# A change to a kernel

A Trainium2 kernel in raw Bass. Each change is traced through the code before it is run; then its result is given, and at the end why.

## The inputs

The reference program's inputs, by name, type and shape:

~~~text
x: float32 [64, 64, 512]
itok_B_0_7: int32 [64]
itok_B_0_6: int32 [64]
L0_cond_weights: float32 [8, 64, 64]
L0_ffn_w_gate_up: float32 [4096, 512]
L0_ffn_w_proj: float32 [512, 2048]
L1_cond_W: float32 [512, 512]
L1_cond_A: float32 [8, 16, 512]
L1_cond_Bm: float32 [8, 512, 16]
L1_cond_scalings: float32 [8]
L1_ffn_router_w: float32 [4096, 512]
L1_ffn_router_b: float32 [4096]
L1_ffn_expert_w: float32 [8, 512, 512]
L1_ffn_expert_b: float32 [8, 512]
~~~

## The kernel

This version passes the check below. Parts that the changes do not touch are left out, as marked.

~~~python
from contextlib import ExitStack
import concourse.bass as bass
from concourse import mybir
F32 = mybir.dt.float32
F32R = mybir.dt.float32r
BF16 = mybir.dt.bfloat16
I32 = mybir.dt.int32
U16 = mybir.dt.uint16
ALU = mybir.AluOpType
ACT = mybir.ActivationFunctionType
AX = mybir.AxisListType
P = 128
D = 512
DC = D // P
NB_SAMPLES = 64
C = 64
T = NB_SAMPLES * C
BLK = 512
SUB = BLK // P
NBLK = T // BLK
SPB = BLK // C
HID = 4 * D
HC = HID // P
GROUP = 64
E = 8
RANK = 16
NT = T // P
PT = 8
KT = 12
KD = 2
EPS = 1.1920928955078125e-07
SCALE_FLOOR = 1.0011717677116394e-08
UW = 2 * D
UNITS = [u for j in range(HC) for u in ([("up", j), ("down", j // 2)] if j % 2 == 0 else [("up", j)])]
NU = len(UNITS)
def units_of(j):
    return [k for k, u in enumerate(UNITS) if u == ("up", j) or (j % 2 == 0 and u == ("down", j // 2))]
FRONT_AT = {1: ("t0",), 2: ("t1",), 3: ("xa",), 5: ("h0",), 7: ("h1",)}
RING = 6
AHEAD = 2
GU_ORDER = []
FIRST = ["q0", "q1", "q2", "mix0@0", "mix1@0", "mix0@1", "mix1@1"]
for _j in range(HC):
    FIRST.append(f"gu{_j}@0")
    GU_ORDER.append((0, _j))
    if _j + 2 < HC:
        FIRST += [f"q{k}" for k in units_of(_j + 2)]
    if _j >= AHEAD:
        FIRST.append(f"gu{_j - AHEAD}@1")
        GU_ORDER.append((1, _j - AHEAD))
SECOND = ["ss"] + [f"gu{_j}" for _j in range(HC - AHEAD, HC)] + ["t0", "t1", "xa", "h0", "h1"]
GU_ORDER += [(1, _j) for _j in range(HC - AHEAD, HC)]
REST = ["mix0", "mix1", "ss"]
for _j in range(HC):
    REST.append(f"gu{_j}")
    REST += FRONT_AT.get(_j, ())
TAIL = ["ss", "t0", "t1", "xa", "h0", "h1"]
KEPT = list(range(HC - RING, HC - 1))
SECOND_ORDER = KEPT + list(range(HC - RING)) + [HC - 1]
def second_slot(p):
    if p == HC - 1:
        return (HC - 1) % RING
    return KEPT[p % len(KEPT)] % RING
def use(i, name):
    if isinstance(i, int):
        if i < 2 and f"{name}@{i}" in FIRST:
            n = FIRST.index(f"{name}@{i}")
        elif i == 0:
            n = FIRST.index(name)
        elif i == 1:
            n = len(FIRST) + SECOND.index(name)
        elif i == NBLK:
            n = len(FIRST) + len(SECOND) + (NBLK - 2) * len(REST) + TAIL.index(name)
        else:
            n = len(FIRST) + len(SECOND) + (i - 2) * len(REST) + REST.index(name)
        return n, n
    base = len(FIRST) + len(SECOND) - 2 * len(REST) + REST.index(name)
    return i * len(REST) + base, base
def gu_count(i, j):
    return GU_ORDER.index((i, j)) if isinstance(i, int) and i < 2 else i * HC + j
def first_block(i):
    return isinstance(i, int) and i == 0
assert len(REST) % 2 == 0 and len(FIRST) % 2 == 0 and len(SECOND) % 2 == 0
def build(nc, x, idx7, idx6, cond_w, w_ffn, WcT, AT, Bt, scal, rwT, rb, ewT, eb, out):
    h_dram = nc.dram_tensor("h_scratch", (NT, P, DC, 2, P), F32, kind="Internal").ap()
    lead_dram = nc.dram_tensor("lead_scratch", (NT, P, D), F32, kind="Internal").ap()
    code_dram = nc.dram_tensor("code_scratch", (NT, P, 2 * D), BF16, kind="Internal").ap()
    hid_dram = nc.dram_tensor("hid_scratch", (HC - RING, P, BLK), F32, kind="Internal").ap()
    x1_dram = nc.dram_tensor("x1_scratch", (T, D), F32, kind="Internal").ap()
    root = ExitStack()
    with root:
        def sb(name, shape, dt, ctx=root):
            return ctx.enter_context(nc.sbuf_tensor(name, shape, dt))
        def pb(name, shape, ctx=root, dt=F32):
            return ctx.enter_context(nc.psum_tensor(name, shape, dt))
        def sem(name):
            return root.enter_context(nc.semaphore(name))
# ... lines 98 to 102 left out
        py = ExitStack()
# ... lines 104 to 107 left out
        wc_lo = sb("wc_lo", [P, DC, D], F32R, pa)
        a_hi = sb("a_hi", [P, DC, P], F32R, pa)
        a_lo = sb("a_lo", [P, DC, P], F32R, pa)
        b_hi = sb("b_hi", [P, D], F32R, pa)
        b_lo = sb("b_lo", [P, D], F32R, pa)
# ... lines 113 to 116 left out
        hid1 = sb("hid1", [P, RING, BLK], F32, pa)
# ... lines 118 to 120 left out
        hid = sb("hid", [P, 2, BLK], F32, pa)
# ... lines 122 to 136 left out
        q_raw = sb("q_raw", [P, 3, UW], F32, pq)
# ... lines 138 to 160 left out
        HO = D // 2
# ... lines 162 to 174 left out
        L = sb("L", [P, 2, E, HO], F32, p2)
# ... lines 176 to 198 left out
        raw_small = sem("raw_small")
# ... lines 200 to 203 left out
        ident_ready = sem("ident_ready")
        w_hi_ready = sem("w_hi_ready")
        w_lo_ready = sem("w_lo_ready")
# ... lines 207 to 214 left out
        qraw_in = [sem(f"qraw_in{b}") for b in range(3)]
# ... lines 216 to 233 left out
        w_done = sem("w_done")
# ... lines 235 to 263 left out
        A_USES = len(FIRST) + len(SECOND) + (NBLK - 2) * len(REST) + len(TAIL)
        def l1_use(l, name):
            return use(l + 1, name)
        def act_halves(i, k):
            if isinstance(i, int) and i == 0:
                return k
            return 2 + (i - 1) * 6 + k
        def l1_halves(l, k):
            if isinstance(l, int) and l == NBLK - 1:
                return 2 + (NBLK - 1) * 6 + k
            return act_halves(l + 1, 2 + k)
        XB = x.rearrange("(i s p) t -> i p s t", s=SUB, p=P)
        X1B = x1_dram.rearrange("(i s p) t -> i p s t", s=SUB, p=P)
        HB = h_dram.rearrange("(i s) p c v k -> i c v p s k", s=SUB)
        HT = h_dram.rearrange("n p c v k -> n p (c v k)")
        OT = out.rearrange("(n p) d -> n p d", p=P)
        X1T = x1_dram.rearrange("(n p) d -> n p d", p=P)
        RWT = rwT.rearrange("(c p) (e o) -> e p c o", p=P, o=D)
        EWT = ewT.rearrange("(c p) (e o) -> e p c o", p=P, o=D)
        def one(ap, i):
            if isinstance(i, int):
                return ap[i]
            names = " ".join("abcdef"[:len(ap.shape) - 1])
            return ap[bass.ds(i, 1)].rearrange(f"z {names} -> (z a) {names[2:]}"
                                               .replace("(z a)", "(z a)"))
        @block.sync
        def _(sp):
            def gather_mix(i, w, done):
                for q in range(SPB):
                    v = sp.value_load(subject_i[0:1, bass.ds(i * SPB + q, 1)], min_val=0, max_val=E - 1)
                    r = (q % 2) * C
                    sp.dma_start(w[r:r + C, q // 2, r:r + C],
                                 cond_w[bass.ds(v * C, C), :]).then_inc(done, 16)
            def load_h(n, u):
                sp.dma_start(hb[:, u, :, :, :].bitcast(F32).rearrange("p c v k -> p (c v k)"), one(HT, n)).then_inc(hb_in[u], 16)
            def keep_hid(j):
                sp.wait_ge(drained, use(1, f"gu{j}")[0] + 1)
                sp.dma_start(hid_dram[j], hid1[:, j % RING, :]).then_inc(hid1_out[j % RING], 16)
            def fetch_hid(r):
                p = len(KEPT) + r
                sp.wait_ge(hid1_out[r % RING], 16 * (r // RING + 1))
                sp.wait_ge(lo_ready, HC + r + 1)
                sp.wait_ge(sq_ready, HC + r + 1)
                sp.dma_start(hid1[:, second_slot(p), :], hid_dram[r]).then_inc(hid1_in[second_slot(p)], 16)
            sp.dma_start(subject_i[:, :], idx7).then_inc(subject_in, 16)
            sp.dma_start(hid[:, 0, :].rearrange("p (c n) -> p c n", c=DC),
                         AT.rearrange("(c p) n -> p c n", p=P)).then_inc(raw_small, 16)
            sp.dma_start(hid[:, 1, :], Bt).then_inc(raw_small, 16)
            sp.wait_ge(dconst, 2)
            sp.wait_ge(subject_in, 16)
            gather_mix(0, mixw, mixw_in)
            sp.dma_start(x_res[:, :, :], one(XB, 1)).then_inc(xmix1_in, 16)
            gather_mix(1, mixw1, mixw1_in)
            sp.dma_start(idx_i[:, :], idx6).then_inc(small_in, 16)
            sp.dma_start(scal_sb[:, :], scal).then_inc(small_in, 16)
            for k in range(3, NU):
                sp.wait_ge(q_in, 2 * (k - 2))
                sp.dma_start(q_raw[:, k % 3, :], w_ffn[k]).then_inc(qraw_in[k % 3], 16)
                if k == 5:
                    sp.wait_ge(drained, use(1, "mix1")[0] + 1)
                    sp.dma_start(x_mix[:, :, :], WcT.rearrange("(c p) n -> p c n", p=P)).then_inc(raw_small, 16)
                    sp.dma_start(x_res[:, :, :], one(XB, 0)).then_inc(xres_in, 16)
                for j in range(HC - RING):
                    if k == units_of(j + RING)[0]:
                        keep_hid(j)
            for r in range(3):
                fetch_hid(r)
            sp.wait_ge(w_lo_ready, 3)
            sp.dma_start(x_mix[:, :, :], one(XB, 2)).then_inc(xmix_in, 16)
            gather_mix(2, mixw, mixw_in)
            for r in range(3, HC - RING):
                fetch_hid(r)
            with sp.Fori(3, NBLK) as i:
                mixed = sp.snap(use(i - 1, "mix1")[0] + 1)
                sp.wait_ge(drained, mixed)
                sp.dma_start(x_mix[:, :, :], one(XB, i)).then_inc(xmix_in, 16)
# ... lines 340 to 351 left out
            def spill(n, u):
                sp.dma_start(one(lead_dram, n), lead[:, u, :]).then_inc(spilled, 16)
                sp.dma_start(one(code_dram, n), slot_code[:, u, :, :].bitcast(BF16).rearrange("p a n -> p (a n)")).then_inc(spilled, 16)
            def load_choices(n, u):
                sp.dma_start(lead_in[:, u, :], one(lead_dram, n)).then_inc(spill_in[u], 16)
                sp.dma_start(code_in[:, u, :, :].rearrange("p a n -> p (a n)"), one(code_dram, n)).then_inc(spill_in[u], 16)
# ... lines 358 to 389 left out
            def ahead(n, u, wait):
                sp.wait_ge(bias_step, wait)
                sp.dma_start(xin[:, u, :], one(X1T, n + 2)).then_inc(x1_in[u], 16)
            def ahead_choices(n, u, wait):
                sp.wait_ge(summed, wait)
                load_choices(n + 3, 1 - u)
# ... lines 396 to 408 left out
        def _(pool):
            nc.gpsimd.iota(adapter_i[:, :], pattern=[[0, 1]], base=0, channel_multiplier=1).then_inc(consts, 1)
            nc.gpsimd.memset(ident[:, :], 0.0).then_inc(ident_ready, 1)
            pool.wait_ge(ident_ready, 1)
            nc.gpsimd.affine_select(out=ident[:, :], in_=ident[:, :], compare_op=ALU.not_equal, fill=1.0,
                                    base=0, pattern=[[-1, P]], channel_multiplier=1).then_inc(ident_ready, 1)
            nc.gpsimd.memset(minus_half[:, :], -0.5).then_inc(ident_ready, 1)
            pool.wait_ge(ident_ready, 3)
            def power(i):
                pool.wait_ge(drained, use(i + 1, "ss")[0] + 1)
                if not (isinstance(i, int) and i == 0):
                    pool.wait_ge(x1_ready, i * SUB)
                nc.gpsimd.tensor_tensor(inv[:, :], var[:, :], minus_half[:, :], ALU.pow).then_inc(inv_ready, 1)
            power(0)
            with pool.Fori(1, NBLK - 1) as i:
                power(i)
            power(NBLK - 1)
        @block.scalar
        def _(act):
            def small_weights():
                act.wait_ge(raw_small, 32)
                nc.scalar.activation(a_hi[:, :, :], hid[:, 0, :].rearrange("p (c n) -> p c n", c=DC), ACT.Copy).then_inc(w_hi_ready, 1)
                nc.scalar.activation(b_hi[:, :], hid[:, 1, :], ACT.Copy).then_inc(w_hi_ready, 1)
            def linear_weights():
                act.wait_ge(raw_small, 48)
                act.wait_ge(filled, use(1, f"gu{HC - 1}")[0] + 1)
                nc.scalar.activation(wc_hi[:, :, :], x_mix[:, :, :], ACT.Copy).then_inc(w_hi_ready, 1)
            def mix(i):
                y = y1_hi if isinstance(i, int) and i == 1 else y_hi
                for u in range(2):
                    n, s = use(i, f"mix{u}")
                    act.wait_ge(filled, n + 1)
                    nc.scalar.activation(y[:, 2 * u:2 * u + 2, :], slot[s % 2][:, :, :], ACT.Copy)\
                        .then_inc(act_half, 1)
            def quant_in(k):
                act.wait_ge(qraw_in[k % 3], 16 * (k // 3 + 1))
                if k >= 3:
                    act.wait_ge(q_done, k - 2)
                nc.scalar.activation(q_mag[:, k % 3, :], q_raw[:, k % 3, :], ACT.Abs).then_inc(q_in, 1)
                nc.scalar.activation(q_sign[:, k % 3, :], q_raw[:, k % 3, :], ACT.Sign).then_inc(q_in, 1)
            def quant_out(k):
                act.wait_ge(q_done, k + 1)
                what, j = UNITS[k]
                if what == "up":
                    nc.scalar.activation(wgu[:, :, 2 * j * P:(2 * j + 2) * P],
                                         q_res[:, k % 2, :].rearrange("p (c k) -> p c k", c=DC), ACT.Copy).then_inc(w_done, 1)
                else:
                    nc.scalar.activation(wpj[:, 2 * j:2 * j + 2, :],
                                         q_res[:, k % 2, :].rearrange("p (c k) -> p c k", c=2), ACT.Copy).then_inc(w_done, 1)
            def silu(i, j):
                n, s = use(i, f"gu{j}")
                act.wait_ge(filled, n + 1)
                if isinstance(i, int) and i < 2:
                    k = gu_count(i, j)
                    if k >= 2:
                        act.wait_ge(drained, use(GU_ORDER[k - 2][0], f"gu{GU_ORDER[k - 2][1]}")[0] + 1)
                else:
                    k = j
                    act.wait_ge(drained, (use(i, f"gu{j - 2}")[0] if j >= 2 else use(i, "mix0")[0]) + 1)
                nc.scalar.activation(gate[:, k % 2, :], slot[s % 2][:, 0, :], ACT.Silu).then_inc(gate_ready, 1)
            def high_and_square(i, j, h):
                if not (first_block(i) and j < 2):
                    act.wait_ge(proj_done, i * HC + (j - 1))
                nc.scalar.activation(hid_hi[:, j % 2, :], h, ACT.Copy).then_inc(hi_ready, 1)
                if not (first_block(i) and j == 0):
                    act.wait_ge(ss_ready, i * HC + j)
                nc.scalar.activation(sq[:, :], h, ACT.Square).then_inc(sq_ready, 1)
            def hidden(i, j):
                act.wait_ge(drained, use(i, f"gu{j}")[0] + 1)
                high_and_square(i, j, hid[:, j % 2, :])
            def second_hidden(p):
                j = SECOND_ORDER[p]
                if j in KEPT or j == HC - 1:
                    act.wait_ge(drained, use(1, f"gu{j}")[0] + 1)
                else:
                    act.wait_ge(hid1_in[second_slot(p)], 16 * (j // len(KEPT) + 1))
                high_and_square(1, p, hid1[:, second_slot(p), :])
            def turn(l, u):
                n, s = l1_use(l, f"t{u}")
                act.wait_ge(filled, n + 1)
                nc.scalar.activation(x1t_hi[:, 2 * u:2 * u + 2, :], slot[s % 2][:, :, :], ACT.Copy).then_inc(act_half, 1)
                if u == 1 and not (isinstance(l, int) and l == NBLK - 1):
                    act.wait_ge(x1_stored, (l + 1) * 16)
                    act.dma_start(x_res[:, :, :], one(XB, l + 1)).then_inc(xres_in, 16)
            def adapt(l):
                act.wait_ge(xa_masked, l + 1)
                nc.scalar.activation(xa_hi[:, :], xa[:, :], ACT.Copy).then_inc(xa_hi_ready, 1)
            def copy_h(l, u):
                n, s = l1_use(l, f"h{u}")
                act.wait_ge(filled, n + 1)
                if u == 1:
                    act.wait_ge(h_stored, l * 128 + 64)
                nc.scalar.activation(ht[:, :, 0, :], slot[s % 2][:, :, :], ACT.Copy).then_inc(act_half, 1)
            def send_h(l, u):
                n, s = l1_use(l, f"h{u}")
                act.wait_ge(drained, n + 1)
                for b in range(2):
                    for v in range(2):
                        dst = HB[l, 2 * u + b, v] if isinstance(l, int) else \
                            HB[bass.ds(l, 1), 2 * u + b, v].rearrange("z p s k -> (z p) s k")
                        act.dma_start(dst, ht[:, b, v, :].bitcast(F32).rearrange("p (s k) -> p s k", k=P))\
                            .then_inc(h_stored, 16)
            def store_h(l, u):
                copy_h(l, u)
                send_h(l, u)
            def store_x1(i):
                act.wait_ge(x1_ready, (i + 1) * SUB)
                act.dma_start(one(X1B, i), x_res[:, :, :]).then_inc(x1_stored, 16)
            for k in range(3):
                act.dma_start(q_raw[:, k % 3, :], w_ffn[k]).then_inc(qraw_in[k % 3], 16)
            act.dma_start(x_mix[:, :, :], one(XB, 0)).then_inc(xmix_in, 16)
            for k in range(3):
                quant_in(k)
            mix(0)
            quant_out(0)
            mix(1)
            small_weights()
            quant_in(3)
            for j in range(HC):
                if j == 0:
                    quant_out(1)
                silu(0, j)
                for k in units_of(j + 1):
                    quant_out(k)
                hidden(0, j)
                for k in units_of(j + 2):
                    if k + 1 < NU and k + 1 > 3:
                        quant_in(k + 1)
                if j >= AHEAD:
                    silu(1, j - AHEAD)
            second_hidden(0)
            for j in range(HC - AHEAD, HC):
                silu(1, j)
            linear_weights()
            store_x1(0)
            for p in range(1, HC):
                second_hidden(p)
                if p in (2, 3):
                    turn(0, p - 2)
                if p == 5:
                    adapt(0)
# ... lines 550 to 554 left out
            with act.Fori(2, NBLK) as i:
                mix(i)
                for j in range(HC):
                    silu(i, j)
# ... lines 559 to 570 left out
            def split_router(e):
                act.wait_ge(rraw_in[e], 16)
                nc.scalar.activation(rw_hi[:, e, :, :], rraw[:, e, :, :], ACT.Copy).then_inc(rhi, 1)
            act.wait_ge(proj_done, NBLK * HC)
            split_router(0)
# ... lines 576 to 591 left out
            def seed(s, b):
                nc.scalar.activation(plane[b][:, :, :], bias_sb[:, s, 2 * b:2 * b + 2, :], ACT.Copy).then_inc(seeded, 1)
            def evacuate(n, s, planes=range(4)):
                for b in planes:
                    act.wait_ge(plane_filled, n * PT + (4 * s + b + 1))
                    nc.scalar.activation(L[:, s, 2 * b:2 * b + 2, :], plane[b][:, :, :], ACT.Copy).then_inc(evac, 1)
                    if not (isinstance(n, int) and n == NT - 1 and s == 1):
                        act.wait_ge(evac, n * PT + (4 * s + b + 1))
                        seed(1 - s, b)
            def stand(n, s):
                act.wait_ge(tour, n * (2 * KT) + (s + 1) * KT)
                if not isinstance(n, int) or n * 2 + s > 1:
                    act.wait_ge(code_done, n * 2 + (s - 1))
                flat = L[:, s, :, :].rearrange("p e n -> p (e n)")
                nc.scalar.activation(sgn[:, s, :], flat, ACT.Sign).then_inc(signs, 1)
                act.wait_ge(signs, n * 4 + (2 * s + 1))
                nc.scalar.activation(sgn[:, s, :], sgn[:, s, :], ACT.Relu, scale=255.0, bias=one_col[:, :]).then_inc(signs, 1)
            def router(n, u):
                evacuate(n, 0)
                if not (isinstance(n, int) and n == 0):
                    stand(n - 1, 1)
                evacuate(n, 1)
                stand(n, 0)
            def weigh(n, u, trip):
                act.wait_ge(spill_in[u], trip * 32 + 32)
                if not (isinstance(n, int) and n < 2):
                    act.wait_ge(summed, n * E - E)
                nc.scalar.activation(wts[:, u, 0, :], lead_in[:, u, :], ACT.Sigmoid).then_inc(w_ready, 1)
                nc.scalar.activation(wts[:, u, 1, :], lead_in[:, u, :], ACT.Sigmoid, scale=-1.0).then_inc(w_ready, 1)
# ... lines 621 to 637 left out
            def split_expert(e):
                act.wait_ge(eraw_in[e], 16)
                nc.scalar.activation(ew_hi[:, e, :, :], eraw[:, e, :, :], ACT.Copy).then_inc(ehi, 1)
            evacuate(NT - 1, 0)
            stand(NT - 2, 1)
# ... lines 643 to 654 left out
            def store(n, u):
                act.wait_ge(exp_step, n * E + E)
                act.dma_start(one(OT, n), res[:, u, :]).then_inc(out_done[u], 16)
            def load_h(n, u):
                act.dma_start(hb[:, u, :, :, :].bitcast(F32).rearrange("p c v k -> p (c v k)"), one(HT, n)).then_inc(hb_in[u], 16)
# ... lines 660 to 666 left out
        @block.vector
        def _(dve):
            nc.vector.memset(mixw[:, :, :], 0.0).then_inc(dconst, 1)
            nc.vector.memset(mixw1[:, :, :], 0.0).then_inc(dconst, 1)
            nc.vector.memset(ones_col[:, :], 1.0).then_inc(dconst, 1)
            nc.vector.memset(group_mean[:, :], 0.0).then_inc(dconst, 1)
            dve.wait_ge(dconst, 4)
            for g in range(P // GROUP):
                o = slice(g * GROUP, (g + 1) * GROUP)
                nc.vector.memset(group_mean[o, o], 1.0 / GROUP).then_inc(dconst, 1)
            def small_weights():
                dve.wait_ge(w_hi_ready, 2)
                nc.vector.tensor_tensor(a_lo[:, :, :], hid[:, 0, :].rearrange("p (c n) -> p c n", c=DC),
                                        a_hi[:, :, :].bitcast(F32), ALU.subtract).then_inc(w_lo_ready, 1)
                nc.vector.tensor_tensor(b_lo[:, :], hid[:, 1, :], b_hi[:, :].bitcast(F32), ALU.subtract).then_inc(w_lo_ready, 1)
                dve.wait_ge(small_in, 32)
                dve.wait_ge(consts, 1)
                nc.vector.tensor_scalar(adapter_i[:, :], adapter_i[:, :], 4, None, ALU.logical_shift_right).then_inc(lm, 1)
                nc.vector.tensor_copy(lmask[:, :], idx_i[:, :]).then_inc(lm, 1)
                dve.wait_ge(lm, 2)
                nc.vector.tensor_copy(adapter_f[:, :], adapter_i[:, :]).then_inc(lm, 1)
                dve.wait_ge(lm, 3)
                nc.vector.tensor_scalar(lmask[:, :], lmask[:, :], adapter_f[:, 0:1], scal_sb[:, 0:1],
                                        ALU.is_equal, ALU.mult).then_inc(lm, 1)
            def linear_weights():
                dve.wait_ge(w_hi_ready, 3)
                nc.vector.tensor_tensor(wc_lo[:, :, :], x_mix[:, :, :], wc_hi[:, :, :].bitcast(F32), ALU.subtract).then_inc(w_lo_ready, 1)
            def mix(i):
                hi, lo = (y1_hi, y1_lo) if isinstance(i, int) and i == 1 else (y_hi, y_lo)
                for u in range(2):
                    n, s = use(i, f"mix{u}")
                    dve.wait_ge(act_half, act_halves(i, u) + 1)
                    nc.vector.tensor_tensor(lo[:, 2 * u:2 * u + 2, :], slot[s % 2][:, :, :],
                                            hi[:, 2 * u:2 * u + 2, :].bitcast(F32), ALU.subtract).then_inc(drained, 1)
            def quant(k):
                n, s = use(0, f"q{k}")
                dve.wait_ge(filled, n + 1)
                mag, sign, res_k = q_mag[:, k % 3, :], q_sign[:, k % 3, :], q_res[:, k % 2, :]
                nc.vector.tensor_scalar(q_scale[:, :], slot[s % 2][:, :, :].rearrange("p a n -> p (a n)"),
                                        SCALE_FLOOR, None, ALU.max).then_inc(drained, 1)
                dve.wait_ge(drained, n + 1)
                nc.vector.tensor_tensor(q_gap[:, :], q_scale[:, :], mag, ALU.subtract).then_inc(q_step, 1)
                if k >= 2:
                    dve.wait_ge(w_done, k - 1)
                dve.wait_ge(q_step, 4 * k + 1)
                nc.vector.tensor_tensor(res_k, q_gap[:, :], mag, ALU.add).then_inc(q_step, 1)
                nc.vector.tensor_tensor(q_gap[:, :], q_gap[:, :], mag, ALU.is_lt).then_inc(q_step, 1)
                dve.wait_ge(q_step, 4 * k + 3)
                nc.vector.tensor_tensor(res_k, res_k, q_gap[:, :], ALU.mult).then_inc(q_step, 1)
                dve.wait_ge(q_step, 4 * k + 4)
                dve.wait_ge(q_in, 2 * k + 2)
                nc.vector.tensor_tensor(res_k, res_k, sign, ALU.mult).then_inc(q_done, 1)
            def product(i, j):
                n, s = use(i, f"gu{j}")
                dve.wait_ge(gate_ready, gu_count(i, j) + 1)
                if not (first_block(i) and j < 2):
                    dve.wait_ge(sq_ready, i * HC + (j - 1))
                    dve.wait_ge(lo_ready, i * HC + (j - 1))
                elif j == 0:
                    dve.wait_ge(w_lo_ready, 2)
                g = gu_count(i, j) % 2 if isinstance(i, int) else j % 2
                nc.vector.tensor_tensor(hid[:, j % 2, :], gate[:, g, :], slot[s % 2][:, 1, :], ALU.mult).then_inc(drained, 1)
            def second_product(j):
                n, s = use(1, f"gu{j}")
                dve.wait_ge(gate_ready, gu_count(1, j) + 1)
                if j >= RING:
                    dve.wait_ge(hid1_out[j % RING], 16 * (j // RING))
                nc.vector.tensor_tensor(hid1[:, j % RING, :], gate[:, gu_count(1, j) % 2, :], slot[s % 2][:, 1, :],
                                        ALU.mult).then_inc(drained, 1)
            def low_and_squares(i, j, h):
                dve.wait_ge(hi_ready, i * HC + (j + 1))
                if not (first_block(i) and j < 2):
                    dve.wait_ge(proj_done, i * HC + (j - 1))
                nc.vector.tensor_tensor(hid_lo[:, j % 2, :], h, hid_hi[:, j % 2, :].bitcast(F32),
                                        ALU.subtract).then_inc(lo_ready, 1)
                dve.wait_ge(sq_ready, i * HC + (j + 1))
                if j == 0:
                    if not first_block(i):
                        dve.wait_ge(filled, use(i, "ss")[0] + 1)
                    nc.vector.tensor_copy(sumsq[:, :], sq[:, :]).then_inc(ss_ready, 1)
                else:
                    dve.wait_ge(ss_ready, i * HC + j)
                    nc.vector.tensor_tensor(sumsq[:, :], sumsq[:, :], sq[:, :], ALU.add).then_inc(ss_ready, 1)
            def hidden(i, j):
                product(i, j)
                low_and_squares(i, j, hid[:, j % 2, :])
            def second_hidden(p):
                low_and_squares(1, p, hid1[:, second_slot(p), :])
            def finish(i):
                n, s = use(i + 1, "ss")
                dve.wait_ge(filled, n + 1)
                dve.wait_ge(proj_done, (i + 1) * HC)
                if not (isinstance(i, int) and i == 0):
                    dve.wait_ge(inv_ready, i)
                nc.vector.tensor_scalar(var[:, :], slot[s % 2][:, 0, 0:SUB], 1.0 / HID, EPS, ALU.mult, ALU.add).then_inc(drained, 1)
                dve.wait_ge(inv_ready, i + 1)
                dve.wait_ge(xres_in, 16 * (i + 1))
                for k in range(SUB):
                    nc.vector.scalar_tensor_tensor(x_res[:, k, :], pj[k][:, :], inv[:, k:k + 1], x_res[:, k, :],
                                                   ALU.mult, ALU.add).then_inc(x1_ready, 1)
            def turn(l, u):
                n, s = l1_use(l, f"t{u}")
                dve.wait_ge(act_half, l1_halves(l, u) + 1)
                nc.vector.tensor_tensor(x1t_lo[:, 2 * u:2 * u + 2, :], slot[s % 2][:, :, :],
                                        x1t_hi[:, 2 * u:2 * u + 2, :].bitcast(F32), ALU.subtract).then_inc(drained, 1)
            def adapt(l):
                n, s = l1_use(l, "xa")
                dve.wait_ge(filled, n + 1)
                if isinstance(l, int):
                    m = lmask[:, l * SPB:(l + 1) * SPB]
                else:
                    m = lmask[:, bass.ds(l * SPB, SPB)]
                nc.vector.tensor_tensor(xa[:, :].rearrange("p (b c) -> p b c", c=C),
                                        slot[s % 2][:, 0, :].rearrange("p (b c) -> p b c", c=C),
                                        m.unsqueeze(2).to_broadcast([P, SPB, C]), ALU.mult).then_inc(xa_masked, 1)
                dve.wait_ge(xa_hi_ready, l + 1)
                nc.vector.tensor_tensor(xa_lo[:, :], xa[:, :], xa_hi[:, :].bitcast(F32), ALU.subtract).then_inc(drained, 1)
            def split_h(l, u):
                n, s = l1_use(l, f"h{u}")
                dve.wait_ge(act_half, l1_halves(l, 2 + u) + 1)
                nc.vector.tensor_tensor(ht[:, :, 1, :], slot[s % 2][:, :, :], ht[:, :, 0, :].bitcast(F32),
                                        ALU.subtract).then_inc(drained, 1)
            for k in range(3):
                quant(k)
            mix(0)
            mix(1)
            small_weights()
            for j in range(HC):
                product(0, j)
                units = units_of(j + 2)
                if units:
                    quant(units[0])
                low_and_squares(0, j, hid[:, j % 2, :])
                for k in units[1:]:
                    quant(k)
                if j >= AHEAD:
                    second_product(j - AHEAD)
            finish(0)
            for j in range(HC - AHEAD, HC):
                second_product(j)
            second_hidden(0)
            linear_weights()
            for p in range(1, HC):
                second_hidden(p)
                if p in (2, 3):
                    turn(0, p - 2)
                if p == 5:
                    adapt(0)
# ... lines 815 to 818 left out
            with dve.Fori(2, NBLK) as i:
                mix(i)
                finish(i - 1)
                for j in range(HC):
# ... lines 823 to 831 left out
            def split_router(e):
                dve.wait_ge(rhi, e + 1)
                nc.vector.tensor_tensor(rw_lo[:, e, :, :], rraw[:, e, :, :], rw_hi[:, e, :, :].bitcast(F32),
                                        ALU.subtract).then_inc(rlo, 1)
            finish(NBLK - 1)
            turn(NBLK - 1, 0)
# ... lines 838 to 852 left out
            FIELD = 0x7F800000
            FOLD = 0x7B80
            def highest(chosen):
                nc.vector.tensor_scalar(digits[:, 0, :].bitcast(I32), chosen.bitcast(I32), FIELD, None,
                                        ALU.bitwise_and).then_inc(dec, 1)
            def others(chosen):
                tt(digits[:, 1, :], chosen, digits[:, 0, :], ALU.subtract).then_inc(dec, 1)
            def keep(u, s):
                upper = digits[:, :, :].bitcast(U16).rearrange("p a (n b) -> p a n b", b=2)[:, :, :, 1]
                nc.vector.tensor_scalar(slot_code[:, u, :, s * HO:(s + 1) * HO], upper, FOLD, None,
                                        ALU.bitwise_and).then_inc(code_read, 1)
            def half(n, s, u, decode=True):
                cnt = [0]
                def step(ins):
                    ins.then_inc(tour, 1)
                    cnt[0] += 1
                def after(k):
                    dve.wait_ge(tour, n * (2 * KT) + (s * KT + k))
# ... lines 871 to 874 left out
                def before(k):
                    return n * (2 * KD) + ((s - 1) * KD + k)
# ... lines 877 to 903 left out
                if s == 0 and not (isinstance(n, int) and n < 2):
                    dve.wait_ge(spilled, n * 32 - 32)
                tt(lead[:, u, s * HO:(s + 1) * HO], m1[:, :], m2[:, :], ALU.subtract).then_inc(lead_ready, 1)
                if decode:
                    if s == 1 and not (isinstance(n, int) and n < 2):
# ... lines 909 to 912 left out
            def decode_last():
                k = (2 * NT - 1) * KD
                dve.wait_ge(code_done, 2 * NT)
                highest(code[1][:, 0, :])
                dve.wait_ge(dec, k + 1)
                others(code[1][:, 0, :])
                dve.wait_ge(dec, k + 2)
                keep(1, 1)
            def router(n, u):
                half(n, 0, u)
                half(n, 1, u)
            def total(n, e, k):
                if e == 0:
                    dve.wait_ge(w_ready, n * 2 + 2)
                if not (isinstance(n, int) and n == 0 and e == 0):
                    dve.wait_ge(summed, n * E + e)
                nc.vector.scalar_tensor_tensor(
                    lead_in[:, k % 2, :].bitcast(BF16).rearrange("p (a n) -> p a n", a=2), code_in[:, k % 2, :, :], float(2 ** (E - e)), wts[:, k % 2, :, :],
                    ALU.is_equal, ALU.mult, accum_out=c_ring[:, k, e:e + 1]).then_inc(summed, 1)
# ... lines 932 to 945 left out
            def split_expert(e):
                dve.wait_ge(ehi, e + 1)
                nc.vector.tensor_tensor(ew_lo[:, e, :, :], eraw[:, e, :, :], ew_hi[:, e, :, :].bitcast(F32),
                                        ALU.subtract).then_inc(elo, 1)
            for e in range(3):
                split_expert(e)
# ... lines 952 to 957 left out
            def bias(n, e, k, trip):
                u = k % 2
                if e == 0:
                    dve.wait_ge(x1_in[u], trip * 16)
                    dve.wait_ge(summed, n * E + E)
                else:
                    dve.wait_ge(bias_step, n * E + e)
                nc.vector.scalar_tensor_tensor(acc[:, u, :], eb_sb[:, e, :], c_ring[:, k, e:e + 1],
                                               (xin if e == 0 else acc)[:, u, :], ALU.mult, ALU.add).then_inc(bias_step, 1)
            def expert(n, e, k, trip):
                u = k % 2
                if e == 0:
                    dve.wait_ge(bias_step, n * E + E)
                else:
                    dve.wait_ge(exp_step, n * E + e)
                dve.wait_ge(ex_filled, n * E + (e + 1))
                if e == E - 1 and not (isinstance(n, int) and n < 2):
                    dve.wait_ge(out_done[u], trip * 16)
                nc.vector.scalar_tensor_tensor((res if e == E - 1 else acc)[:, u, :], ex[e][:, :], c_ring[:, k, e:e + 1],
                                               acc[:, u, :], ALU.mult, ALU.add).then_inc(exp_step, 1)
            def tile(n, k, pair):
                for e in range(E):
                    expert(n, e, k, pair)
                    if not isinstance(n, int) or n + 2 < NT:
                        total(n + 2, e, (k + 2) % 4)
                    if not isinstance(n, int) or n + 1 < NT:
                        bias(n + 1, e, (k + 1) % 4, pair + 1 + k % 2)
# ... lines 985 to 995 left out
        def _(pe):
            mm = nc.tensor.matmul
            def take(n):
                if not (isinstance(n, int) and n < 2):
                    pe.wait_ge(drained, n - 1)
            def mix(i):
                second = isinstance(i, int) and i == 1
                if second:
                    pe.wait_ge(xmix1_in, 16)
                    pe.wait_ge(mixw1_in, 16 * SPB)
                else:
                    pe.wait_ge(xmix_in, 16 if first_block(i) else i * 16)
                    pe.wait_ge(mixw_in, 16 * SPB if first_block(i) else i * (16 * SPB))
                data, w = (x_res, mixw1) if second else (x_mix, mixw)
                for u in range(2):
                    n, s = use(i, f"mix{u}")
                    take(n)
                    for b in range(2):
                        c = 2 * u + b
                        for k in range(SUB):
                            last = mm(slot[s % 2][:, b, k * P:(k + 1) * P], data[:, k, c * P:(c + 1) * P], w[:, k, :],
                                      start=True, stop=True)
                    last.then_inc(filled, 1)
            def quant(k):
                n, s = use(0, f"q{k}")
                take(n)
                pe.wait_ge(q_in, 2 * k + 1)
                for b in range(2):
                    last = mm(slot[s % 2][:, b, :], group_mean[:, :], q_mag[:, k % 3, b * D:(b + 1) * D], start=True, stop=True)
                last.then_inc(filled, 1)
            def gu(i, j):
                n, s = use(i, f"gu{j}")
                take(n)
                if j == 0:
                    pe.wait_ge(drained, use(i, "mix1")[0] + 1)
                if first_block(i):
                    pe.wait_ge(w_done, units_of(j)[-1] + 1)
                hi, lo = (y1_hi, y1_lo) if isinstance(i, int) and i == 1 else (y_hi, y_lo)
                for g in range(2):
                    r = 2 * j + g
                    for c in range(DC):
                        for v, y in enumerate((hi, lo)):
                            last = mm(slot[s % 2][:, g, :], wgu[:, c, r * P:(r + 1) * P], y[:, c, :],
                                      start=(c == 0 and v == 0), stop=(c == DC - 1 and v == 1))
                last.then_inc(filled, 1)
            def proj(i, j, w=None):
                w = j if w is None else w
                pe.wait_ge(lo_ready, i * HC + (j + 1))
                if j == 0 and not first_block(i):
                    pe.wait_ge(x1_ready, i * SUB)
                for k in range(SUB):
                    for v, h in enumerate((hid_hi, hid_lo)):
                        last = mm(pj[k][:, :], h[:, j % 2, k * P:(k + 1) * P], wpj[:, w, :],
                                  start=(j == 0 and v == 0), stop=(j == HC - 1 and v == 1))
                last.then_inc(proj_done, 1)
            def squares(i):
                n, s = use(i + 1, "ss")
                take(n)
                pe.wait_ge(ss_ready, (i + 1) * HC)
                for k in range(SUB):
                    last = mm(slot[s % 2][:, 0, k:k + 1], sumsq[:, k * P:(k + 1) * P], ones_col[:, :], start=True, stop=True)
                last.then_inc(filled, 1)
            def turn(l, u):
                pe.wait_ge(x1_ready, (l + 1) * SUB)
                n, s = l1_use(l, f"t{u}")
                take(n)
                for b in range(2):
                    c = 2 * u + b
                    for k in range(SUB):
                        last = nc.tensor.transpose(slot[s % 2][:, b, k * P:(k + 1) * P],
                                                   x_res[:, k, c * P:(c + 1) * P], ident[:, :])
                last.then_inc(filled, 1)
            def adapt(l):
                n, s = l1_use(l, "xa")
                take(n)
                pe.wait_ge(drained, l1_use(l, "t1")[0] + 1)
                prods = [(w, y, c) for c in range(DC) for w, y in ((a_hi, x1t_hi), (a_hi, x1t_lo), (a_lo, x1t_hi))]
                for q, (w, y, c) in enumerate(prods):
                    last = mm(slot[s % 2][:, 0, :], w[:, c, :], y[:, c, :], start=(q == 0), stop=(q == len(prods) - 1))
                last.then_inc(filled, 1)
            def linear(l, u):
                n, s = l1_use(l, f"h{u}")
                take(n)
                for b in range(2):
                    o = slice((2 * u + b) * P, (2 * u + b + 1) * P)
                    q = 0
                    for c in range(DC):
                        for w, y in ((wc_hi, x1t_hi), (wc_hi, x1t_lo), (wc_lo, x1t_hi)):
                            mm(slot[s % 2][:, b, :], w[:, c, o], y[:, c, :], start=(q == 0), stop=False)
                            q += 1
                    if u == 0 and b == 0:
                        pe.wait_ge(drained, l1_use(l, "xa")[0] + 1)
                    mm(slot[s % 2][:, b, :], b_hi[:, o], xa_hi[:, :], start=False, stop=False)
                    mm(slot[s % 2][:, b, :], b_hi[:, o], xa_lo[:, :], start=False, stop=False)
                    last = mm(slot[s % 2][:, b, :], b_lo[:, o], xa_hi[:, :], start=False, stop=True)
                last.then_inc(filled, 1)
            pe.wait_ge(dconst, 4 + P // GROUP)
            for k in range(3):
                quant(k)
            mix(0)
            mix(1)
            pe.wait_ge(ident_ready, 2)
            for j in range(HC):
                gu(0, j)
                for k in units_of(j + 2):
                    quant(k)
                if j >= AHEAD:
                    gu(1, j - AHEAD)
                if j >= 1:
                    proj(0, j - 1)
            proj(0, HC - 1)
            squares(0)
            for j in range(HC - AHEAD, HC):
                gu(1, j)
            for p in range(HC - 1):
                proj(1, p, SECOND_ORDER[p])
                if p in (1, 2):
                    turn(0, p - 1)
                if p == 4:
                    adapt(0)
                if p == 6:
                    linear(0, 0)
                if p == 9:
                    linear(0, 1)
            with pe.Fori(2, NBLK) as i:
                mix(i)
                proj(i - 1, HC - 1)
                squares(i - 1)
# ... lines 1124 to 1144 left out
            def codes(n, s):
                pe.wait_ge(signs, n * 4 + (2 * s + 2))
                if not (isinstance(n, int) and n == 0):
                    pe.wait_ge(code_read, n * 2 + (s - 1))
                for e in range(E):
                    last = mm(code[s][:, 0, :], pow_id[:, e, :], sgn[:, s, e * HO:(e + 1) * HO],
                              start=(e == 0), stop=(e == E - 1))
                last.then_inc(code_done, 1)
# ... lines 1153 to 1204 left out
def kernel(**inputs):
# ... lines 1206 to 1209 left out
    up = g["L0_ffn_w_gate_up"].reshape(2, HC, P, DC, P).transpose(1, 4, 3, 0, 2).reshape(HC, P, UW)
    down = g["L0_ffn_w_proj"].reshape(D, HC // 2, 2, P).transpose(1, 3, 2, 0).reshape(HC // 2, P, UW)
# ... lines 1212 to 1228 left out
    for name, a in laid_out.items():
        a = np.ascontiguousarray(a)
        arrays[f"in_{name}"] = a
        args.append(nc.dram_tensor(f"in_{name}", a.shape, mybir.dt.from_np(a.dtype), kind="ExternalInput").ap())
    args.append(nc.dram_tensor("out_0", (T, D), F32, kind="ExternalOutput").ap())
# ... lines 1234 to 1237 left out
~~~

## The check

Each version is built for the chip and then run in the instruction-level simulator with its race detector on. The run must end, and the outputs must be finite and agree with the reference within bounds. A version can fail by a data race, a semaphore race, a deadlock, NaN or inf, wrong values, a read of memory that it has not written, or a refusal by the build. The simulator fills memory that was never written with NaN and refuses most reads of bytes that still belong to an earlier tile.

## Change 1, to the kernel above

~~~diff
--- before.py
+++ after.py
@@ -39,12 +39,21 @@
 RING = 6
 AHEAD = 2
 GU_ORDER = []
-FIRST = ["q0", "q1", "q2", "mix0@0", "mix1@0", "mix0@1", "mix1@1"]
+FIRST = ["q0", "mix0@0", "mix1@0", "q1"]
+def quant_at(j):
+    if j < 2:
+        return [2 * j + 2, 2 * j + 3]
+    return units_of(j + 2) if j + 2 < HC else []
+def quant_before(j):
+    if j < 2:
+        return [1] if j == 0 else [3]
+    return quant_at(j - 1)
 for _j in range(HC):
     FIRST.append(f"gu{_j}@0")
     GU_ORDER.append((0, _j))
-    if _j + 2 < HC:
-        FIRST += [f"q{k}" for k in units_of(_j + 2)]
+    FIRST += [f"q{k}" for k in quant_at(_j)]
+    if _j == 1:
+        FIRST += ["mix0@1", "mix1@1"]
     if _j >= AHEAD:
         FIRST.append(f"gu{_j - AHEAD}@1")
         GU_ORDER.append((1, _j - AHEAD))
@@ -306,14 +315,14 @@
                 sp.wait_ge(sq_ready, HC + r + 1)
                 sp.dma_start(hid1[:, second_slot(p), :], hid_dram[r]).then_inc(hid1_in[second_slot(p)], 16)
             sp.dma_start(subject_i[:, :], idx7).then_inc(subject_in, 16)
-            sp.dma_start(hid[:, 0, :].rearrange("p (c n) -> p c n", c=DC),
-                         AT.rearrange("(c p) n -> p c n", p=P)).then_inc(raw_small, 16)
-            sp.dma_start(hid[:, 1, :], Bt).then_inc(raw_small, 16)
             sp.wait_ge(dconst, 2)
             sp.wait_ge(subject_in, 16)
             gather_mix(0, mixw, mixw_in)
             sp.dma_start(x_res[:, :, :], one(XB, 1)).then_inc(xmix1_in, 16)
             gather_mix(1, mixw1, mixw1_in)
+            sp.dma_start(hid1[:, RING - 2, :].rearrange("p (c n) -> p c n", c=DC),
+                         AT.rearrange("(c p) n -> p c n", p=P)).then_inc(raw_small, 16)
+            sp.dma_start(hid1[:, RING - 1, :], Bt).then_inc(raw_small, 16)
             sp.dma_start(idx_i[:, :], idx6).then_inc(small_in, 16)
             sp.dma_start(scal_sb[:, :], scal).then_inc(small_in, 16)
             for k in range(3, NU):
@@ -427,8 +436,8 @@
         def _(act):
             def small_weights():
                 act.wait_ge(raw_small, 32)
-                nc.scalar.activation(a_hi[:, :, :], hid[:, 0, :].rearrange("p (c n) -> p c n", c=DC), ACT.Copy).then_inc(w_hi_ready, 1)
-                nc.scalar.activation(b_hi[:, :], hid[:, 1, :], ACT.Copy).then_inc(w_hi_ready, 1)
+                nc.scalar.activation(a_hi[:, :, :], hid1[:, RING - 2, :].rearrange("p (c n) -> p c n", c=DC), ACT.Copy).then_inc(w_hi_ready, 1)
+                nc.scalar.activation(b_hi[:, :], hid1[:, RING - 1, :], ACT.Copy).then_inc(w_hi_ready, 1)
             def linear_weights():
                 act.wait_ge(raw_small, 48)
                 act.wait_ge(filled, use(1, f"gu{HC - 1}")[0] + 1)
@@ -514,26 +523,28 @@
             def store_x1(i):
                 act.wait_ge(x1_ready, (i + 1) * SUB)
                 act.dma_start(one(X1B, i), x_res[:, :, :]).then_inc(x1_stored, 16)
-            for k in range(3):
-                act.dma_start(q_raw[:, k % 3, :], w_ffn[k]).then_inc(qraw_in[k % 3], 16)
+            act.dma_start(q_raw[:, 0, :], w_ffn[0]).then_inc(qraw_in[0], 16)
             act.dma_start(x_mix[:, :, :], one(XB, 0)).then_inc(xmix_in, 16)
-            for k in range(3):
-                quant_in(k)
+            for k in range(1, 3):
+                act.dma_start(q_raw[:, k, :], w_ffn[k]).then_inc(qraw_in[k], 16)
+            quant_in(0)
+            quant_in(1)
             mix(0)
             quant_out(0)
-            mix(1)
-            small_weights()
-            quant_in(3)
+            quant_in(2)
             for j in range(HC):
-                if j == 0:
-                    quant_out(1)
                 silu(0, j)
-                for k in units_of(j + 1):
+                for k in quant_before(j):
                     quant_out(k)
                 hidden(0, j)
-                for k in units_of(j + 2):
-                    if k + 1 < NU and k + 1 > 3:
+                for k in quant_at(j):
+                    if k + 1 < NU:
                         quant_in(k + 1)
+                if j == 0:
+                    quant_out(2)
+                if j == 1:
+                    mix(1)
+                    small_weights()
                 if j >= AHEAD:
                     silu(1, j - AHEAD)
             second_hidden(0)
@@ -676,9 +687,9 @@
                 nc.vector.memset(group_mean[o, o], 1.0 / GROUP).then_inc(dconst, 1)
             def small_weights():
                 dve.wait_ge(w_hi_ready, 2)
-                nc.vector.tensor_tensor(a_lo[:, :, :], hid[:, 0, :].rearrange("p (c n) -> p c n", c=DC),
+                nc.vector.tensor_tensor(a_lo[:, :, :], hid1[:, RING - 2, :].rearrange("p (c n) -> p c n", c=DC),
                                         a_hi[:, :, :].bitcast(F32), ALU.subtract).then_inc(w_lo_ready, 1)
-                nc.vector.tensor_tensor(b_lo[:, :], hid[:, 1, :], b_hi[:, :].bitcast(F32), ALU.subtract).then_inc(w_lo_ready, 1)
+                nc.vector.tensor_tensor(b_lo[:, :], hid1[:, RING - 1, :], b_hi[:, :].bitcast(F32), ALU.subtract).then_inc(w_lo_ready, 1)
                 dve.wait_ge(small_in, 32)
                 dve.wait_ge(consts, 1)
                 nc.vector.tensor_scalar(adapter_i[:, :], adapter_i[:, :], 4, None, ALU.logical_shift_right).then_inc(lm, 1)
@@ -722,13 +733,13 @@
                 if not (first_block(i) and j < 2):
                     dve.wait_ge(sq_ready, i * HC + (j - 1))
                     dve.wait_ge(lo_ready, i * HC + (j - 1))
-                elif j == 0:
-                    dve.wait_ge(w_lo_ready, 2)
                 g = gu_count(i, j) % 2 if isinstance(i, int) else j % 2
                 nc.vector.tensor_tensor(hid[:, j % 2, :], gate[:, g, :], slot[s % 2][:, 1, :], ALU.mult).then_inc(drained, 1)
             def second_product(j):
                 n, s = use(1, f"gu{j}")
                 dve.wait_ge(gate_ready, gu_count(1, j) + 1)
+                if j in (RING - 2, RING - 1):
+                    dve.wait_ge(w_lo_ready, 2)
                 if j >= RING:
                     dve.wait_ge(hid1_out[j % RING], 16 * (j // RING))
                 nc.vector.tensor_tensor(hid1[:, j % RING, :], gate[:, gu_count(1, j) % 2, :], slot[s % 2][:, 1, :],
@@ -786,19 +797,20 @@
                 dve.wait_ge(act_half, l1_halves(l, 2 + u) + 1)
                 nc.vector.tensor_tensor(ht[:, :, 1, :], slot[s % 2][:, :, :], ht[:, :, 0, :].bitcast(F32),
                                         ALU.subtract).then_inc(drained, 1)
-            for k in range(3):
-                quant(k)
+            quant(0)
             mix(0)
-            mix(1)
-            small_weights()
+            quant(1)
             for j in range(HC):
                 product(0, j)
-                units = units_of(j + 2)
+                units = quant_at(j)
                 if units:
                     quant(units[0])
                 low_and_squares(0, j, hid[:, j % 2, :])
                 for k in units[1:]:
                     quant(k)
+                if j == 1:
+                    mix(1)
+                    small_weights()
                 if j >= AHEAD:
                     second_product(j - AHEAD)
             finish(0)
@@ -1029,7 +1041,7 @@
                 if j == 0:
                     pe.wait_ge(drained, use(i, "mix1")[0] + 1)
                 if first_block(i):
-                    pe.wait_ge(w_done, units_of(j)[-1] + 1)
+                    pe.wait_ge(w_done, UNITS.index(("up", j)) + 1)
                 hi, lo = (y1_hi, y1_lo) if isinstance(i, int) and i == 1 else (y_hi, y_lo)
                 for g in range(2):
                     r = 2 * j + g
@@ -1041,6 +1053,8 @@
             def proj(i, j, w=None):
                 w = j if w is None else w
                 pe.wait_ge(lo_ready, i * HC + (j + 1))
+                if first_block(i):
+                    pe.wait_ge(w_done, UNITS.index(("down", j // 2)) + 1)
                 if j == 0 and not first_block(i):
                     pe.wait_ge(x1_ready, i * SUB)
                 for k in range(SUB):
@@ -1090,19 +1104,20 @@
                     last = mm(slot[s % 2][:, b, :], b_lo[:, o], xa_hi[:, :], start=False, stop=True)
                 last.then_inc(filled, 1)
             pe.wait_ge(dconst, 4 + P // GROUP)
-            for k in range(3):
-                quant(k)
+            quant(0)
             mix(0)
-            mix(1)
-            pe.wait_ge(ident_ready, 2)
+            quant(1)
             for j in range(HC):
                 gu(0, j)
-                for k in units_of(j + 2):
+                for k in quant_at(j):
                     quant(k)
+                if j == 1:
+                    mix(1)
                 if j >= AHEAD:
                     gu(1, j - AHEAD)
                 if j >= 1:
                     proj(0, j - 1)
+            pe.wait_ge(ident_ready, 2)
             proj(0, HC - 1)
             squares(0)
             for j in range(HC - AHEAD, HC):
~~~

### Trace

1. Hunks in order.
 - Schedule: `FIRST` becomes q0, mix0@0, mix1@0, q1, then per `_j` gu, `quant_at(_j)`, with mix@1 after `_j == 1`; adds `quant_at`, `quant_before`.
 - SP: AT and Bt go to `hid1` slots 4 and 5 instead of `hid` 0 and 1, issued after both gathers; `raw_small`.
 - ACT `small_weights`: reads `hid1` 4 and 5.
 - ACT program: w_ffn[0], x, then w_ffn[1..2]; new order of `quant_in`, `quant_out`, `mix(1)`, `small_weights`.
 - DVE `small_weights`: reads `hid1` 4 and 5.
 - DVE `product` drops the `w_lo_ready` wait; `second_product` gains it for j 4 and 5.
 - DVE program: new order.
 - PE `gu`: `w_done` threshold for the up unit only; `proj` gains a `w_done` wait for the down unit.
 - PE program: new order; the `ident_ready` wait moves after the loop.

2. Unit and use numbers. UNITS is up0, down0, up1, up2, down1, up3, up4, down2, up5, and so on; NU = 24. `quant_at(0)` = [2, 3], `quant_at(1)` = [4, 5], `quant_at(2)` = `units_of(4)` = [6, 7], `quant_at(3)` = [8], `quant_at(13)` = [23]. The uses are: q0 0, mix0@0 1, mix1@0 2, q1 3, gu0@0 4, q2 5, q3 6, gu1@0 7, q4 8, q5 9, mix0@1 10, mix1@1 11, gu2@0 12, q6 13, q7 14, gu0@1 15. The members of `FIRST` are the same set as before, so its length keeps its parity and the assert holds.

3. Do PE and DVE follow this order? PE: `quant(0)`, `mix(0)`, `quant(1)`, `gu(0, 0)`, q2, q3, `gu(0, 1)`, q4, q5, `mix(1)`, `proj(0, 0)`, `gu(0, 2)`. DVE: `quant(0)`, `mix(0)`, `quant(1)`, `product(0, 0)`, q2, low, q3, `product(0, 1)`, q4, low, q5, `mix(1)`, `small_weights`. Both match the list, so the slot parities and the `take` counts agree.

4. Are the ACT counts in order? `quant_out` runs 0; 1, 2 at j=0; 3 at j=1; 4, 5 at j=2; up to 23 at j=14. `quant_in` runs 0, 1, 2; 3, 4 at j=0; 5, 6 at j=1; 7, 8 at j=2; up to 23 at j=12. Each index occurs once and ascends, so `q_in` and `w_done` mean what their waiters assume.

5. Moved staging. AT fills 4 x 128 = 512 columns of `hid1` slot 4 and Bt fills slot 5, each within BLK. The first other writers of those slots are `second_product(4)` and `second_product(5)`, and `if j in (RING - 2, RING - 1):` makes them wait for `w_lo_ready` 2, which the DVE subtracts raise after their reads. ACT's own reads came earlier, by `dve.wait_ge(w_hi_ready, 2)`. `hid` is no longer staged into, so the dropped wait in `product` guarded nothing that remains.

6. The relaxed `gu` threshold: `gu(0, 0)` waits for `w_done` 1 and `gu(0, 1)` for 3, the up units they read. `proj(0, 0)` reads `wpj[:, 0, :]`, written by `quant_out(1)`, and waits for `w_done` 2. Moving `ident_ready` past the loop leaves it ahead of the first `turn`, the only printed PE reader of `ident`.

7. Now the start is run with semaphore values. SP issues w_ffn[3] once `q_in` is 2, w_ffn[4] at 4 and w_ffn[5] at 6. ACT's `quant_in(0)`, `quant_in(1)`, `mix(0)`, `quant_out(0)` and `quant_in(2)` bring `q_in` to 6. So the transfers for k = 3, 4, 5 are all issued, giving `qraw_in[0]`, `[1]` and `[2]` 32 each when they land.

8. ACT at j=0: `silu(0, 0)` waits for `filled` 5. `quant_out(1)` waits for `q_done` 2, met by DVE `quant(1)` before `product(0, 0)`. `hidden(0, 0)` waits for `drained` 5. `quant_in(3)` and `quant_in(4)` need `qraw_in` 32 and `q_done` 1 and 2. `quant_out(2)` needs `q_done` 3, from DVE `quant(2)`, whose own `w_done` wait is 1. All of these are met.

9. ACT at j=1: `silu(0, 1)` needs `filled` 8; `gu(0, 1)` needs `w_done` 3, raised by `quant_out(2)`. `quant_out(3)` needs `q_done` 4; DVE `quant(3)` follows `low_and_squares(0, 0)`, which the earlier `hidden(0, 0)` feeds. `hidden(0, 1)` needs `drained` 8. `quant_in(5)` needs `qraw_in[2]` at 16 * (5 // 3 + 1) = 32, met, and `q_done` 3, met.

10. Next on ACT, still before `mix(1)`, is `quant_in(6)`, since `quant_at(1)` ends in 5 and `if k + 1 < NU:` admits 6. It runs `act.wait_ge(qraw_in[k % 3], 16 * (k // 3 + 1))`, so `qraw_in[0]` must reach 48. Who raises it? w_ffn[0] gives 16, w_ffn[3] gives 32, and only SP's w_ffn[6] gives 48. ACT's own loads cover k = 0, 1, 2 only.

11. Can SP reach k=6? Its k=5 trip, unaltered by the diff, runs `sp.wait_ge(drained, use(1, "mix1")[0] + 1)` after issuing w_ffn[5]. The old list put mix1@1 at use 6, so the threshold was 7. The new list puts it at 11, so SP stops until `drained` is 12.

12. What brings `drained` to 12? DVE increments it once per use in the order of step 3. q4 and q5 can complete: `quant(4)` needs `w_done` 3, `quant(5)` needs 4 from `quant_out(3)`, and `quant_in(5)` supplies magnitude and sign. That gives `drained` 10. Then DVE `mix(1)` waits `dve.wait_ge(act_half, act_halves(i, u) + 1)`, i.e. 3, and `mix(0)` on ACT left it at 2. The third increment comes from ACT's `mix(1)`, which is queued behind `quant_in(6)`.

13. The ring closes: ACT waits at `quant_in(6)` for w_ffn[6]; SP waits at k=5 for `drained` 12; DVE waits in `mix(1)` for `act_half` 3; ACT would raise that only after `quant_in(6)`. Could another engine break it? PE can fill both slots of mix@1 (`take(10)` needs 9, `take(11)` needs 10), then `proj(0, 0)`, and `gu(0, 2)` at use 12 needs `drained` 11. PE increments neither `drained` nor `act_half`. GpSimd's `power(0)` waits for a much later use. No timing of transfers alters the cycle, since each of the three waits is an unconditional instruction ahead of the increment the next one needs.

14. Anything met sooner? The accesses up to the stall are ordered: `x_mix` still holds block 0 until SP passes its wait, and `q_mag` slot reuse is held by `q_done` at k - 2. The new `hid1` reads by `small_weights` come after `mix(1)` and are never reached. No illegal operand appears, as `hid1` is SBUF with the dtype `hid` had. The omitted lines declare `hid_hi` and others that this part only uses under unchanged names.

15. Weighing: one fault is found, certain on every schedule, at ACT j=1. The forecast is that the run stops for ever with SP at `drained` 12, ACT at `qraw_in[0]` 48 and DVE at `act_half` 3.

Verdict before the run: it deadlocks (chance of passing: 3 in 100).

### Result

The version deadlocked.

~~~text
DeadlockException: Deadlock detected!
simulate(): machine quiescent with 10 timeline(s) still parked — deadlock:
  Core 0: DVE waits for ACT, ACT waits for SP, SP waits for DVE.
  The program has branches, so an instruction said to be still to come may never run.
  Core 0: DVE is stuck at I-2436 (TensorTensor, kernel.py:710): act_half (Sem131) is 2 and must be >= 3. ACT I-1016 (Activation, kernel.py:450) would add 1, but comes 3 instructions after I-1012, where ACT is stuck; 15 more instructions would add to it.
  Core 0: ACT is stuck at I-1012 (EventSemaphore, just before kernel.py:456): qraw_in0 (Sem126) is 32 and must be >= 48. SP I-326 (DMACopy, kernel.py:330) would add 16, but comes 2 instructions after I-323, where SP is stuck; 5 more instructions would add to it.
  Core 0: SP is stuck at I-323 (DMACopy, kernel.py:333): drained (Sem130) is 10 and must be >= 12. DVE I-2436 (TensorTensor, kernel.py:710) would add 1, but DVE is stuck at it; 85 more instructions would add to it.
  Core 0: PL is stuck at I-939 (TensorTensor, kernel.py:430): drained (Sem130) is 10 and must be >= 59. DVE I-2436 (TensorTensor, kernel.py:710) would add 1, but DVE is stuck at it; 85 more instructions would add to it
~~~

## Trying a fix

Step 13 found this ring: DVE lacks `act_half` 3 (has 2), ACT lacks `qraw_in0` 48 (has 32), and SP lacks `drained` 12 (has 10). ACT must run `mix(1)` after `quant_in(5)`, which use 9 needs, but before `quant_in(6)`.

~~~diff
--- before.py
+++ after.py
@@ -539,11 +539,11 @@
                 hidden(0, j)
                 for k in quant_at(j):
+                    if k == quant_at(1)[-1]:
+                        mix(1)
+                        small_weights()
                     if k + 1 < NU:
                         quant_in(k + 1)
                 if j == 0:
                     quant_out(2)
-                if j == 1:
-                    mix(1)
-                    small_weights()
                 if j >= AHEAD:
                     silu(1, j - AHEAD)
~~~

ACT now raises `act_half` to 4 before it needs w_ffn[6]. DVE brings `drained` to 12 and SP goes on. Instruction counts stay equal. `small_weights` needs only AT and Bt, issued before SP's wait. The new risk is WcT's `raw_small` increment beside the wait for 32; it follows w_ffn[5] landing, queued behind AT and Bt. Later `keep_hid` waits need no weights still unissued. Left-out buffer overlaps remain a modest risk, so a pass is likely. Chance of passing: 85 in 100.

The patched version passed the check.

The pass confirms that the ring is gone, on a simulator run and not on a chip. The patch cures the fault and keeps the change's order of uses; it gives up running `quant_in(6)` ahead of `mix(1)` and `small_weights`. "ACT must run `mix(1)`" before `quant_in(6)` is too strong: SP's `drained` wait could instead stand after the load of `w_ffn[6]`. The ring order argued for `raw_small` rests on w_ffn[5] having landed: a place behind AT and Bt in a ring does not by itself order a later write after an earlier one. The version before the change leaves the wait for 32 beside WcT's increment in the same way.

## Why change 1 failed

The deciding rule, from the code, is that an unconditional wait holds up every later increment in its own queue. Before the change, ACT ran `mix(1)` ahead of `quant_in(3)`, so SP's wait for mix1@1 needed no weights that SP had yet to load. A chip would hang as well, whatever the timing; the Trainium skill's page on hangs lists unsatisfiable waits as a cause. Not run on a chip.

The trace in hindsight. Steps 10 to 13 decided it, and they hold: the message shows the same three waits, with `drained` at the value step 12 computed. Step 13's remark that GpSimd waits for "a much later use" also matches.

The failing run does not test the moved `hid1` staging of step 5, because it stopped before `small_weights`; the patched version keeps that staging, ran it and passed. Step 14 leaned on omitted declarations, which did not matter to the deadlock.

To carry over. When a use list is reordered, recompute every wait threshold derived from `use(...)`, also on lines the diff does not touch, and check that no increment such a wait needs, directly or through other queues, is queued behind a wait for something that the waiting queue issues only afterwards.
